# A change to a kernel

A Trainium2 kernel in raw Bass. Each change is traced through the code before it is run; then its result is given, and at the end why.

## The inputs

The reference program's inputs, by name, type and shape:

~~~text
x: float32 [8, 256, 128]
ctx_768: float32 [8, 256, 96]
L0_xattn_W_Q: float32 [128, 128]
L0_xattn_W_K: float32 [96, 128]
L0_xattn_W_V: float32 [96, 128]
L0_xattn_W_O: float32 [128, 128]
L0_xattn_ln_lat_g: float32 [128]
L0_xattn_ln_lat_b: float32 [128]
L0_xattn_ln_in_g: float32 [96]
L0_xattn_ln_in_b: float32 [96]
L0_ffn_W_r: float32 [128, 128]
L0_ffn_W_k: float32 [128, 128]
L0_ffn_W_v: float32 [128, 128]
L0_ffn_mu_r: float32 [128]
L0_ffn_mu_k: float32 [128]
L1_xattn_Wq: float32 [128, 128]
L1_xattn_bq: float32 [128]
L1_xattn_Wk: float32 [96, 128]
L1_xattn_bk: float32 [128]
L1_xattn_Wv: float32 [96, 128]
L1_xattn_bv: float32 [128]
L1_xattn_W1: float32 [128, 256]
L1_xattn_b1: float32 [256]
L1_xattn_W2: float32 [256, 128]
L1_xattn_b2: float32 [128]
L1_ffn_router_w: float32 [8, 128]
L1_ffn_w_gate: float32 [8, 256, 128]
L1_ffn_w_up: float32 [8, 256, 128]
L1_ffn_w_down: float32 [8, 128, 256]
L2_xattn_Wq: float32 [128, 128]
L2_xattn_bq: float32 [128]
L2_xattn_Wk: float32 [96, 128]
L2_xattn_bk: float32 [128]
L2_xattn_Wv: float32 [96, 128]
L2_xattn_bv: float32 [128]
L2_xattn_Wo: float32 [128, 128]
L2_xattn_bo: float32 [128]
L2_ffn_ln_g: float32 [128]
L2_ffn_ln_b: float32 [128]
L2_ffn_rW: float32 [128, 8]
L2_ffn_rb: float32 [8]
L2_ffn_W1: float32 [8, 128, 256]
L2_ffn_b1: float32 [8, 256]
L2_ffn_W2: float32 [8, 256, 128]
L2_ffn_b2: float32 [8, 128]
L3_xattn_ln1_g: float32 [128]
L3_xattn_ln1_b: float32 [128]
L3_xattn_ln2_g: float32 [96]
L3_xattn_ln2_b: float32 [96]
L3_xattn_Wq: float32 [128, 128]
L3_xattn_bq: float32 [128]
L3_xattn_Wk: float32 [96, 128]
L3_xattn_bk: float32 [128]
L3_xattn_Wv: float32 [96, 128]
L3_xattn_bv: float32 [128]
L3_xattn_Wo: float32 [128, 128]
L3_xattn_bo: float32 [128]
L3_ffn_gate_w: float32 [8, 128]
L3_ffn_w1: float32 [8, 128, 128]
L3_ffn_w2: float32 [8, 128, 128]
L3_ffn_w3: float32 [8, 128, 128]
L3_ffn_w1s: float32 [1, 128, 128]
L3_ffn_w2s: float32 [1, 128, 128]
L3_ffn_w3s: float32 [1, 128, 128]
~~~

## The kernel

This version passes the check below. Parts that the changes do not touch are left out, as marked.

~~~python
from contextlib import ExitStack
import concourse.bass as bass
from concourse import mybir
import numpy as np
F32 = mybir.dt.float32
BF16 = mybir.dt.bfloat16
ALU = mybir.AluOpType
ACT = mybir.ActivationFunctionType
AX = mybir.AxisListType.X
P = 128
B = 8
T = 256
D = 128
C = 96
NT = B * T // P
EPS = 1e-5
NBLK = 4
BLK = B * T // NBLK
# ... lines 19 to 27 left out
MAXROW = 96
# ... lines 29 to 42 left out
ATT = ("att0", "att1", "att2")
FLOWS = {"att0": ("att0", "att1"), "att2": ("att2",)}
# ... lines 45 to 58 stand in the diff
ALL_ATT = {s: (1, 8) for s in (*ATT, "att3")}
AT_ONCE = ("moe1", "moe2", "att3", "moe3")
# ... lines 61 to 63 left out
EVENTS = {
# ... lines 65 to 97 left out
    "mix_stats_taken": PER_MIX,
    "mix_moments_ready": PER_MIX,
    "mix_var_ready": PER_MIX,
    "mix_rstd_ready": PER_MIX,
# ... lines 102 to 109 stand in the diff
    "val_psum": PER_MIX,
    "val_ready": PER_MIX,
    "gated": PER_MIX,
    "mixed": PER_MIX,
# ... lines 114 to 136 left out
class Counts:
    def __init__(self):
        self.base = {}
        for name, stages in EVENTS.items():
            total = 0
# ... lines 142 to 157 left out
def build(nc, args, out):
    counts = Counts()
    done = counts.done
    with ExitStack() as ctx:
        def sb(name, shape, dt=F32):
            return ctx.enter_context(nc.sbuf_tensor(name, shape, dt))
        sem = {name: ctx.enter_context(nc.semaphore(name)) for name in EVENTS}
        loaded = {name: ctx.enter_context(nc.semaphore(f"loaded_{name}"))
# ... lines 166 to 170 left out
        rows_padded = ctx.enter_context(nc.semaphore("rows_padded"))
# ... lines 172 to 183 left out
        def par(stage, name, rows=P):
            at = 0
            for n, w in PACKS[stage]:
                if n == name:
                    return pack[stage][0:rows, at:at + w]
                at += w
            raise KeyError(name)
# ... lines 191 to 193 left out
        stats = sb("stats", [P, NT, 6])
        moments = sb("moments", [P, NT, 2])
        var_eps = sb("var_eps", [P, 2, NT])
        rstd = sb("rstd", [P, 2, NT])
        neghalf = sb("neghalf", [P, 2, NT])
        z = sb("z", [P, NT, D])
        zt = sb("zt", [P, B, 1 + T])
        ct = sb("ct", [C, 2, T])
        qk = sb("qk", [P, 2, T])
        qk_rest = sb("qk_rest", [P, 2, T])
# ... lines 204 to 210 stand in the diff
        exps = sb("exps", [P, RING, 2 * T])
        nd = sb("nd", [P, REGIONS, T])
        rden = sb("rden", [P, 2, 16])
        o = sb("o", [P, 2, D])
        ot = sb("ot", [P, T])
        hid = sb("hid", [P, 2, T])
# ... lines 217 to 221 left out
        wt = sb("wt", [E, B * T])
        gated = sb("gated", [P, 2, BLK])
# ... lines 224 to 230 stand in the diff
        mix_var = sb("mix_var", [P, 2])
        mix_rstd = sb("mix_rstd", [P, 2])
        v2 = exps[:, 0:2, :].rearrange("p r c -> p (r c)")[:, 0:3 * 2 * D].rearrange("p (i t c) -> p i t c", i=3, t=2)
# ... lines 234 to 239 left out
        ps = ctx.enter_context(nc.psum_tensor("ps", [P, 8, 512], F32))
        TURN, SIDE = 4, 7
        AV, ND = 5, 6
        def sub_heads(s):
# ... lines 244 to 255 stand in the diff
            return head_number(s, a, u) % RING
        def wait_ring(eng, s, a, u):
            g = head_number(s, a, u) - RING
            if g >= 0:
# ... lines 260 to 272 stand in the diff
                yield g - last, heads, p, m, a, d, n
# ... lines 274 to 296 stand in the diff
        def mix_step(flow, g):
            return [b if flow == "att0" and valid(b) else None for b in (g - 4, g - 5, g - 6)]
        def logits_at(s, tiles):
            bank = SIDE if tiles[0] in GROUPS[1] else 1 if s == "moe3" else 5
# ... lines 301 to 306 left out
            return 4 if s == "att3" and i == 3 else i
        def context_event(i):
# ... lines 309 to 316 stand in the diff
            value = done(name, stage, b, k)
            if isinstance(value, int) and value <= 0:
                return
            eng.wait_ge(sem[name], value)
# ... lines 321 to 338 left out
        def _(sp):
            xin = args["x"].rearrange("(n p) d -> p n d", p=P)
            cin = args["ctx"].rearrange("(n p) d -> p n d", p=P)
            sp.dma_start(x_sb[:, 0:2, :], xin[:, 0:2, :]).then_inc(loaded["x0"], 16)
            sp.dma_start(ctx_sb[:, 0:2, :], cin[:, 0:2, :]).then_inc(loaded["ctx0"], 16)
            for s in ("consts", "att0"):
                sp.dma_start(pack[s][:, :], args[s]).then_inc(loaded[s], 16)
            sp.dma_start(x_sb[:, 2:, :], xin[:, 2:, :]).then_inc(loaded["x"], 16)
            sp.dma_start(ctx_sb[:, 2:, :], cin[:, 2:, :]).then_inc(loaded["ctx"], 16)
# ... lines 348 to 352 left out
            for flow in FLOWS:
                for g, heads, (s, p), (sm, m), (sa, a), (sd, d), (sn, n) in steps_of(flow):
                    if valid(p):
                        nh, dh, i = H[s], D // H[s], buf(s, p)
# ... lines 357 to 405 left out
        def _(dve):
# ... lines 407 to 488 left out
            def residual(s, d):
# ... lines 490 to 497 left out
            def place_values(s, p):
                nh, dh = H[s], D // H[s]
# ... lines 500 to 505 left out
                wide = "p t (r i j) c -> p (t r) i j c"
# ... lines 507 to 516 left out
                last.then_inc(sem["v_ready"], 1)
            def beat(flow, step, u):
                tail, heads, (s, p), (sm, m), (sa, a), (sd, d), (sn, n) = step
                total, nxt = B * len(FLOWS[flow]), after(FLOWS[flow][-1])
# ... lines 521 to 562 stand in the diff
            def attention(flow):
                first = FLOWS[flow][0]
                nxt = after(FLOWS[flow][-1])
                dve.wait_ge(loaded[first], 16)
# ... lines 567 to 569 left out
                total = B * len(FLOWS[flow])
                for step in steps_of(flow):
                    tail, heads, (s, p), (sm, m), (sa, a), (sd, d), (sn, n) = step
                    f, f1, f2 = mix_step(flow, tail + total)
# ... lines 574 to 580 stand in the diff
                s = "ffn0"
                wait(dve, "x_updated", "att0", f)
# ... lines 583 to 590 left out
            def mix_apply_norm(f):
# ... lines 592 to 595 left out
                for t in range(2):
# ... lines 597 to 610 stand in the diff
                stats_all(s, 1, GROUPS[1])
                apply_all(s, 1, GROUPS[1])
                for step in range(B + 2):
# ... lines 614 to 627 left out
                    if valid(p):
# ... lines 629 to 631 left out
                        dve.tensor_tensor(v2[:, p % 3, :, :], ps[:, 1, 0:2 * D].rearrange("p (t c) -> p t c", t=2), bv,
                                          ALU.add).then_inc(sem["v_ready"], 1)
# ... lines 634 to 657 left out
                def chain(ins):
                    k = steps_taken.get(s, 0)
                    ins.then_inc(sem["route_steps"], 1)
                    wait(dve, "route_steps", s, 0, k)
                    steps_taken[s] = k + 1
# ... lines 663 to 820 left out
        def _(pool):
            pool.wait_ge(const_ready, 1)
            def make_rstd_all(s, g, tiles):
# ... lines 824 to 829 left out
                rows = 1
                if s == "moe2":
                    last = pool.tensor_scalar(var_eps[:, 1, ts], moments[:, ts, 1], 1.0, EPS, ALU.mult, ALU.add)
                    rows = 2
# ... lines 834 to 850 left out
            def add_bias(s, d):
                wait(pool, "mixed", "ffn0", 99) if s == "att1" and d == B - 1 else None
                wait(pool, "x_updated", s, d - 1)
                bo = par(s, "bo").unsqueeze(1).to_broadcast([P, 2, D])
                pool.tensor_tensor(xb[:, :, :], x_sb[:, 2 * d:2 * d + 2, :], bo, ALU.add).then_inc(sem["xb_ready"], 1)
            def split_max(s, m):
                nh = H[s]
# ... lines 858 to 864 stand in the diff
                wait(pool, "max_split", s, m, 1)
                pool.tensor_copy(parts[1], rest).then_inc(sem["max_split"], 1)
                wait(pool, "max_split", s, m, 2)
                pool.tensor_tensor(parts[2], rest, parts[1], ALU.subtract).then_inc(sem["max_ready"], 1)
            def pad_values():
# ... lines 870 to 873 left out
                for s in ("att0", "att1"):
                    n, dh = sub_heads(s), D // H[s]
                    for i in range(n):
                        for b in range(3):
                            to = values[H[s]][:, b, :, :, :].rearrange("p t (r i j) c -> p (t r) i j c", i=n, j=GROUP)
                            at = i * (STRIP // n) + dh
                            last = pool.memset(to[:, :, i, :, at:at + 1], 1.0)
                last.then_inc(values_padded, 1)
            def attention(flow):
# ... lines 883 to 886 left out
                total = B * len(FLOWS[flow])
                for tail, heads, (s, p), (sm, m), (sa, a), (sd, d), (sn, n) in steps_of(flow):
                    f, f1, f2 = mix_step(flow, tail + total)
                    if valid(d) and d == 0:
                        pool.wait_ge(loaded[sd], 16)
# ... lines 892 to 898 stand in the diff
                                .then_inc(sem["mix_var_ready"], 1)
# ... lines 900 to 906 left out
                        if u == 2 and valid(p):
# ... lines 908 to 910 left out
                            pool.tensor_tensor(qk_parts[:, 2:6:3, :], qk_rest[:, :, :], qk_parts[:, 1:6:3, :],
# ... lines 912 to 925 stand in the diff
                                .then_inc(sem["mixed"], 1)
                    if tail == 1:
                        make_rstd_all(nxt, 0, GROUPS[0])
                    if f1 is not None:
                        wait(pool, "gate_ready", "ffn0", f1)
                        wait(pool, "val_psum", "ffn0", f1 - 1)
                        pool.tensor_tensor(kact, krelu, krelu, ALU.mult).then_inc(sem["kact_ready"], 1)
            for s in STAGES:
# ... lines 934 to 937 left out
                pool.wait_ge(loaded[s], 16)
# ... lines 939 to 947 left out
        def _(act):
# ... lines 949 to 961 left out
            def copy_all(s, chunks=range(4)):
                if chunks[0] == 0:
                    act.wait_ge(loaded[s], 16)
# ... lines 965 to 974 left out
            def fill_stacks(i):
                rows = stack[i][64:MAXROW, 8:16, :, :].rearrange("p h a t -> p (h a t)").bitcast(F32)
# ... lines 977 to 979 left out
                nc.scalar.activation(ones, half, ACT.Copy, scale=-2.0 * TWO_ONES).then_inc(maxrow_ones, 1)
            def beat(flow, step, u):
                tail, heads, (s, p), (sm, m), (sa, a), (sd, d), (sn, n) = step
                total, nxt = B * len(FLOWS[flow]), after(FLOWS[flow][-1])
                f, f1, f2 = mix_step(flow, tail + total)
                if tail == 2 and u == 4:
# ... lines 986 to 1001 stand in the diff
                    nc.scalar.activation(krelu, ps[:, SIDE, 0:T], ACT.Relu)
                    nc.scalar.activation(tanh, ps[:, SIDE, T:2 * T], ACT.Tanh, scale=0.5)\
                        .then_inc(sem["gate_ready"], 1)
                for st, b, h in due(flow, step, u, "a", column_beats):
                    i = slot(st, b, h)
                    scale = float(D // H[st]) ** -0.5
                    wait(act, "cols_psum", st, b, h)
# ... lines 1009 to 1011 left out
                for st, b, r in due(flow, step, u, "a", region_beats):
                    wait(act, "av_done", st, b, (r + 1) * sub_heads(st) - 1)
# ... lines 1014 to 1027 stand in the diff
                        for c in range(2):
# ... lines 1029 to 1036 stand in the diff
                    wait(act, "qk_psum", s, p)
                    wait(act, "qkrest_ready", s, p - 1)
                    if s == "att0":
                        nc.scalar.activation(qk[:, :, :], ps[:, TURN, :].rearrange("p (a t) -> p a t", a=2),
                                             ACT.Copy).then_inc(sem["qk_ready"], 1)
# ... lines 1042 to 1047 left out
            def attention(flow):
                first = FLOWS[flow][0]
                nxt = after(FLOWS[flow][-1])
                act.wait_ge(loaded[first], 16)
                copy_turned(first, 0) if (first, 0) != EARLY else None
                total = B * len(FLOWS[flow])
                for step in steps_of(flow):
                    tail, heads, (s, p), (sm, m), (sa, a), (sd, d), (sn, n) = step
                    f, f1, f2 = mix_step(flow, tail + total)
                    if valid(n) and n == 0:
# ... lines 1058 to 1071 stand in the diff
                wait(act, "route_exp_in", s, 0, g)
                nc.scalar.activation(lg[:, ts, :], rt[0][:, ts, :], ACT.Exp).then_inc(sem["route_exp"], 1)
# ... lines 1074 to 1186 left out
        def _(pe):
# ... lines 1188 to 1244 left out
            def turn_o(s, d, bank):
# ... lines 1246 to 1249 left out
            def project_o(s, d, bank, at=0):
                wait(pe, "ot_ready", s, d)
                for t in range(2):
                    last = pe.matmul(ps[:, bank, at + t * D:at + (t + 1) * D], ot[:, t * P:(t + 1) * P], par(s, "wo"),
                                     start=True, stop=True)
                last.then_inc(sem["proj_psum"], 1)
            def rows(s, m, h):
# ... lines 1257 to 1263 stand in the diff
                                     st[0:MAXROW, h, 1, :], start=True, stop=True)
                last.then_inc(sem["rows_psum"], 1)
            def columns(s, a, h):
                st = stack[buf(s, a)]
                if h == 0:
                    pe.wait_ge(maxrow_in[buf(s, a)], maxrow_total(s, a))
                    pe.wait_ge(maxrow_ones, min(a + 1, 3) if s == "att0" else 3)
# ... lines 1271 to 1274 left out
                last.then_inc(sem["cols_psum"], 1)
            def averages(s, a, j):
                nh, n = H[s], sub_heads(s)
                r, i = j // n, j % n
                if j == 0:
                    wait(pe, "v_ready", s, a)
                if i == 0:
                    wait(pe, "nd_ready", s, a - 1, r)
                wait(pe, "exp_ready", s, a, GROUP * j + GROUP - 1)
                for kt in range(2):
                    for k in range(GROUP):
                        u = GROUP * j + k
                        last = pe.matmul(ps[STRIP * k:STRIP * (k + 1), AV, r * T:(r + 1) * T],
# ... lines 1288 to 1290 left out
                                         skip_group_check=True)
                last.then_inc(sem["av_done"], 1)
            def turn_max(s, m):
# ... lines 1294 to 1300 stand in the diff
                wait(pe, "nd_ready", s, d)
                wait(pe, "x_updated", s, d - 1)
                for t in range(2):
                    for r in range(REGIONS):
                        at = t * 2 * P + r * P
                        last = pe.transpose(ps[:, ND, at:at + P], nd[:, r, t * P:(t + 1) * P], ident)
                last.then_inc(sem["nd_psum"], 1)
            def beat(flow, step, u):
                tail, heads, (s, p), (sm, m), (sa, a), (sd, d), (sn, n) = step
                total, nxt = B * len(FLOWS[flow]), after(FLOWS[flow][-1])
                f, f1, f2 = mix_step(flow, tail + total)
                kv = ct[:, 0, :] if s == "att0" else ctxt_sb[:, p % B * T:(p % B + 1) * T]
                for st, b, h in due(flow, step, u, "a", column_beats):
                    columns(st, b, h)
                if u == 0 and valid(p):
                    wait(pe, "zt_ready", s, p)
# ... lines 1317 to 1340 stand in the diff
                        wait(pe, "val_ready", "ffn0", f2) if f2 is not None else None
                        wait(pe, "ot_ready", st, b)
                        for c in range(2):
                            last = pe.matmul(ps[:, TURN, c * T:(c + 1) * T], par(st, "w1")[:, c * P:(c + 1) * P],
                                             ot[:, :], start=True, stop=True)
# ... lines 1346 to 1365 stand in the diff
                            for c in range(2):
# ... lines 1367 to 1374 stand in the diff
                    wait(pe, "val_ready", "ffn0", f2) if f2 is not None else None
                    wait(pe, "mix_zt_ready", "ffn0", f1) if f1 is not None else None
                    turn(sn, n)
                if tail == 2 and u == 3:
                    wait(pe, "max_done", FLOWS[flow][-1], 99)
# ... lines 1380 to 1388 stand in the diff
                first = FLOWS[flow][0]
                nxt = after(FLOWS[flow][-1])
                pe.wait_ge(loaded[first], 16)
                turn(first, 0) if (first, 0) != EARLY else None
                total = B * len(FLOWS[flow])
                for step in steps_of(flow):
                    tail, heads, (s, p), (sm, m), (sa, a), (sd, d), (sn, n) = step
                    f, f1, f2 = mix_step(flow, tail + total)
                    if valid(p) and p == 0:
                        pe.wait_ge(loaded[s], 16)
                        if s == "att1":
                            pe.wait_ge(loaded["ctxt"], 16)
                    if f1 == 0:
                        pe.wait_ge(loaded["ffn0"], 16)
# ... lines 1403 to 1577 left out
        rows = np.arange(D).reshape(REGIONS, n, GROUP, D // H[s])
# ... lines 1579 to 1599 left out
    got["att1"] = {**att("att1", n), "bv": np.tile(row(f[n + "bv"]), (1, 2)), "w1": f[n + "W1"][averages_order("att1")], "b1": f[n + "b1"].reshape(2, P).T,
                   "w2": f[n + "W2"].reshape(2, P, D).transpose(1, 0, 2).reshape(P, 2 * D), "bo": row(f[n + "b2"])}
# ... lines 1602 to 1621 left out
        at = 0
# ... lines 1623 to 1642 left out
~~~

## The check

Each version is built for the chip and then run in the instruction-level simulator with its race detector on. The run must end, and the outputs must be finite and agree with the reference within bounds. A version can fail by a data race, a semaphore race, a deadlock, NaN or inf, wrong values, a read of memory that it has not written, or a refusal by the build. The simulator fills memory that was never written with NaN and refuses most reads of bytes that still belong to an earlier tile.

## Change 1, to the kernel above

~~~diff
--- before.py
+++ after.py
@@ -45,14 +45,20 @@
 EARLY = ("att2", 0)
 EARLY_BEATS = [(), (), (), (0, 1), (2, 3), (4, 5), (6,), (7,)]
 MOE = ("moe1", "moe2", "moe3")
-FIRST_ROWS = 1
-ROW_SLOTS = {"att0": 5, "att1": 11, "att2": 5}
+ROW_BEATS = {8: [1, 2, 3, 4, 4, 5, 5, 6], 16: [1 + u for u in range(16)]}
+MAX_CHAIN = {8: (0, 2, 2), 16: (0, 2, 2)}
 RING = 8
 GROUP = 4
 STRIP = P // GROUP
 REGIONS = 2
-COL_BEAT = 2
-GROUP_BEAT = COL_BEAT + 5
+COL_BEAT = {8: 3, 16: 5}
+GROUP_LAG = 5
+VALUE_BEAT = 4
+PLACE_BEAT = {8: 5, 16: 7}
+MIX_BEATS = {"stats": (5, 5), "rstd": (6, 6), "norm": (7, 10), "turn": (3, 3), "turned": (4, 4), "rk": (6, 10), "gate": (7, 11),
+             "gated": (5, 6), "mixed": (6, 7)}
+CHAIN = ("turn", "finish", "turn_o", "ot", "proj", "hid", "proj2", "residual")
+CHAIN_BEATS = {8: (1, 2, 4, 5, 6, None, None, 7), 16: (1, 2, 4, 5, 6, 7, 8, 9)}
 H = HEADS
 PER_BATCH = {s: (1, 8) for s in ATT}
 PER_MIX = {"ffn0": (1, 8)}
@@ -102,8 +108,7 @@
     "mix_z_ready": PER_MIX,
     "mix_zt_psum": PER_MIX,
     "mix_zt_ready": PER_MIX,
-    "diff_ready": PER_MIX,
-    "mix_ready": PER_MIX,
+    "mix_scaled": {"ffn0": (2, 1)},
     "rk_psum": PER_MIX,
     "gate_ready": PER_MIX,
     "kact_ready": PER_MIX,
@@ -204,7 +209,8 @@
         qk_parts = sb("qk_parts", [P, 6, T], BF16)
         values = {n: sb(f"values{n}", [P, 3, 2, n, STRIP]) for n in (8, 16)}
         stack = [sb(f"stack{i}", [P, 16, 2, T], BF16) for i in range(3)]
-        negmax = sb("negmax", [P, 2, 16])
+        negmax_of = [sb(f"negmax{i}", [P, 2, 16]) for i in range(2)]
+        negmax = negmax_of[0]
         negmax_rest = sb("negmax_rest", [P, 2, 16])
         negmax_parts = sb("negmax_parts", [P, 2, 48], BF16)
         maxt = sb("maxt", [48, T], BF16)
@@ -224,7 +230,8 @@
         ht = sb("ht", [P, 2, 2, BLK])
         late = stack[0][:, :, :, :].rearrange("p h a t -> p (h a t)").bitcast(F32).rearrange("p (n t) -> p n t", t=BLK)
         scale_sb, zs = late[:, 0:2, :], late[:, 2:4, :]
-        mixd, mixr, mixk, tanh, krelu, kact, val, gv = (ht[:, i // 4, (i // 2) % 2, (i % 2) * T:(i % 2 + 1) * T]
+        mix_w = {n: sb(f"mix_w{n}", [P, 2, P]) for n in ("wk", "wr")}
+        tanh, krelu, kact, val, gv, _, _, _ = (ht[:, i // 4, (i // 2) % 2, (i % 2) * T:(i % 2 + 1) * T]
                                                        for i in range(8))
         mix_stats = sb("mix_stats", [P, 2, 6])
         mix_moments = sb("mix_moments", [P, 2, 2])
@@ -244,12 +251,10 @@
             return H[s] // (GROUP * REGIONS)
         def turned_view(s):
             return ps[:, ND, :].rearrange("p (t h w) -> p t h w", t=2, w=STRIP // sub_heads(s))
-        def rows_at(s, u):
-            n, span = H[s], ROW_SLOTS[s]
-            i = u - FIRST_ROWS
-            return range(i * n // span, (i + 1) * n // span) if 0 <= i < span else range(0)
-        def last_rows(s):
-            return FIRST_ROWS + ROW_SLOTS[s] - 1
+        def row_beats(s):
+            return ROW_BEATS[H[s]]
+        def max_chain(link):
+            return lambda s: [row_beats(s)[-1] + MAX_CHAIN[H[s]]["split turn copy".split().index(link)]]
         def head_number(s, a, u):
             return B * sum(H[t] for t in ATT[:ATT.index(s)]) + a * H[s] + u
         def slot(s, a, u):
@@ -260,13 +265,15 @@
                 eng.wait_ge(sem["av_done"], g // GROUP + 1)
         def buf(s, b):
             return (B * ATT.index(s) + b) % 3
-        def steps_of(flow):
+        def batch_at(flow, g):
             stages = FLOWS[flow]
             last = B * len(stages)
-            def at(g):
-                if g < 0:
-                    return stages[0], g
-                return (stages[g // B], g % B) if g < last else (stages[-1], B + g - last)
+            if g < 0:
+                return stages[0], g
+            return (stages[g // B], g % B) if g < last else (stages[-1], B + g - last)
+        def steps_of(flow):
+            last = B * len(FLOWS[flow])
+            at = lambda g: batch_at(flow, g)
             for g in range(last + 4):
                 p, m, a, d, n = (at(g - lag) for lag in (0, 1, 2, 3, -1))
                 heads = max([H[s] for s, b in (m, a, d) if valid(b)], default=8)
@@ -274,23 +281,26 @@
         def heads_at(flow, tail):
             return next((step[1] for step in steps_of(flow) if step[0] == tail), 0)
         def due(flow, step, u, role, beats):
-            tail, heads = step[0], step[1]
-            k = "pmad".index(role) + 2
-            length = heads_at(flow, tail - 1)
-            now, late = step[k], (step[k + 1] if role != "d" else (step[5][0], step[5][1] - 1))
-            if role == "d" and step[5] == ("att1", 0):
-                late = ("att0", B - 1)
-            for (s, b), first, shift in ((late, length, length), (now, 0, 0)):
-                if valid(b):
-                    for i, at in enumerate(beats(s)):
-                        if at >= first and at - shift == u and (first or at < heads):
-                            yield s, b, i
+            tail, total = step[0], B * len(FLOWS[flow])
+            lag, at = "pmad".index(role), 0
+            for back in range(3):
+                if back:
+                    at += heads_at(flow, tail - back)
+                s, b = batch_at(flow, tail + total - lag - back)
+                if not valid(b):
+                    continue
+                for i, k in enumerate(beats(s)):
+                    if k == at + u and (back == 0 and k < step[1] or back and at <= k):
+                        yield s, b, i
         def group_beats(s):
-            return [GROUP * j + GROUP_BEAT for j in range(H[s] // GROUP)]
+            return [GROUP * j + COL_BEAT[H[s]] + GROUP_LAG for j in range(H[s] // GROUP)]
         def column_beats(s):
-            return [COL_BEAT + u for u in range(H[s])]
-        def after_columns(k):
-            return lambda s: [region_beats(s)[-1] + k - H[s]]
+            return [COL_BEAT[H[s]] + u for u in range(H[s])]
+        def chain(link):
+            def beats(s):
+                k = CHAIN_BEATS[H[s]][CHAIN.index(link)]
+                return [] if k is None or (s != "att1" and link in ("hid", "proj2")) else [region_beats(s)[-1] + k - H[s]]
+            return beats
         def region_beats(s):
             per = H[s] // GROUP // REGIONS
             return [k + 1 for k in group_beats(s)[per - 1::per]]
@@ -309,8 +319,11 @@
             return 4 + i if i else 3
         def wt_bank(s, i):
             return (2, 3, SIDE, SIDE)[i] if s == "moe3" else SIDE
-        def at_beat(heads, narrow, wide):
-            return wide if heads == 16 else narrow
+        def mix_at(what, heads):
+            return MIX_BEATS[what][heads == 16]
+        def batch_before(s, b, back):
+            n = B * ATT.index(s) + b - back
+            return (ATT[n // B], n % B) if n >= 0 else None
         def valid(b):
             return 0 <= b < B
         def wait(eng, name, stage, b, k=None):
@@ -521,42 +534,39 @@
                 f, f1, f2 = mix_step(flow, tail + total)
                 if u == 0 and valid(n):
                     take_stats(sn, n, sn == "att0")
-                if u == at_beat(heads, 4, 4) and f is not None:
+                if u == mix_at("stats", heads) and f is not None:
                     mix_take_stats(f)
-                if valid(m):
-                    for h in rows_at(sm, u):
-                        wait(dve, "rows_psum", sm, m, h)
-                        dve.tensor_reduce(negmax[:, :, h:h + 1].rearrange("p t h -> p (t h)"),
-                                          ps[:, h % 2, :].rearrange("p (t k) -> p t k", t=2),
-                                          AX, ALU.max, negate=True).then_inc(sem["max_done"], 1)
-                for st, b, _ in due(flow, step, u, "d", after_columns(2)):
+                for st, b, h in due(flow, step, u, "m", row_beats):
+                    wait(dve, "rows_psum", st, b, h)
+                    if h == 0:
+                        before_b = batch_before(st, b, 2)
+                        wait(dve, "max_ready", *before_b) if before_b else None
+                    dve.tensor_reduce(negmax_of[b % 2][:, :, h:h + 1].rearrange("p t h -> p (t h)"),
+                                      ps[:, h % 2, :].rearrange("p (t k) -> p t k", t=2),
+                                      AX, ALU.max, negate=True).then_inc(sem["max_done"], 1)
+                for st, b, _ in due(flow, step, u, "d", chain("finish")):
                     finish(st, b)
                 if valid(p) and u == 1:
-                    if s == "att1" and p < 3:
-                        wait(dve, "cols_psum", s, p - 3)
-                        dve.memset(stack[buf(s, p)][64:MAXROW, 0:8, 1, :].bitcast(F32), 0.0).then_inc(rows_padded, 1)
                     wait(dve, "qk_ready", s, p)
                     if total + tail > 0 or flow == "att2":
                         prev_s, prev_b = (s, p - 1) if p else (ATT[ATT.index(s) - 1], B - 1)
                         dve.wait_ge(stack_in[buf(prev_s, prev_b)], stack_total(prev_s, prev_b))
                     dve.tensor_copy(qk_parts[:, 0:6:3, :], qk[:, :, :]).then_inc(sem["qk0_ready"], 1)
-                if f is not None and u == at_beat(heads, 7, 9):
+                if f is not None and u == mix_at("norm", heads):
                     mix_apply_norm(f)
-                if f1 is not None and u == at_beat(heads, 5, 6):
-                    mix_tokens(f1)
-                if valid(p) and u == 5:
+                if valid(p) and u == PLACE_BEAT[heads]:
                     place_values(s, p)
-                if f2 is not None and u == 5:
+                if f2 is not None and u == mix_at("gated", heads):
                     wait(dve, "val_ready", "ffn0", f2)
                     wait(dve, "mixed", "ffn0", f2 - 1)
                     wait(dve, "gate_ready", "ffn0", f2)
                     dve.scalar_tensor_tensor(out=gv, in0=tanh, scalar=1.0, in1=val, op0=ALU.add, op1=ALU.mult)\
                         .then_inc(sem["gated"], 1)
-                for st, b, _ in due(flow, step, u, "d", lambda s: after_columns(8 if s == "att1" else 6)(s)):
+                for st, b, _ in due(flow, step, u, "d", chain("residual")):
                     residual(st, b)
                 if valid(n) and u == heads - 4:
                     apply_norm(sn, n, sn == "att0")
-                if tail == 1 and u == 3:
+                if tail == 1 and u == 6:
                     stats_all(nxt, 0, GROUPS[0])
                 if tail == 2 and u == 1:
                     apply_all(nxt, 0, GROUPS[0])
@@ -574,7 +584,7 @@
                     if valid(n) and n == 0:
                         dve.wait_ge(loaded[sn], 16)
                     if f == 0:
-                        dve.wait_ge(loaded["ffn0"], 16)
+                        scale_mix_weights()
                     for u in range(heads) if (s, p) != EARLY else ():
                         beat(flow, step, u)
             def mix_take_stats(f):
@@ -597,14 +607,15 @@
                     last = dve.tensor_scalar(z[:, 2 + t, :], x_sb[:, 2 * f + t, :], mix_moments[:, t, 0:1],
                                              mix_rstd[:, t:t + 1], ALU.subtract, ALU.mult)
                 last.then_inc(sem["mix_z_ready"], 1)
-            def mix_tokens(f):
-                s = "ffn0"
-                wait(dve, "diff_ready", s, f)
-                wait(dve, "rk_psum", s, f - 1)
-                for name, mix in (("muk", mixk), ("mur", mixr)):
-                    last = dve.scalar_tensor_tensor(out=mix, in0=mixd, scalar=par(s, name), in1=zt[:, 1, 0:T],
-                                                    op0=ALU.mult, op1=ALU.add)
-                last.then_inc(sem["mix_ready"], 1)
+            def scale_mix_weights():
+                dve.wait_ge(loaded["ffn0"], 16)
+                for n, mu in (("wk", "muk"), ("wr", "mur")):
+                    last = dve.tensor_scalar(mix_w[n][:, 1, :], par("ffn0", n), par("ffn0", mu), None, ALU.mult)
+                last.then_inc(sem["mix_scaled"], 1)
+                wait(dve, "mix_scaled", "ffn0", 0, 0)
+                for n in ("wk", "wr"):
+                    last = dve.tensor_tensor(mix_w[n][:, 0, :], par("ffn0", n), mix_w[n][:, 1, :], ALU.subtract)
+                last.then_inc(sem["mix_scaled"], 1)
             def single_head():
                 s = "att3"
                 dve.wait_ge(loaded[s], 16)
@@ -858,7 +869,7 @@
                 wait(pool, "max_done", s, m)
                 wait(pool, "maxt_psum", s, m - 1)
                 parts = [negmax_parts[:, :, j * nh:(j + 1) * nh] for j in range(3)]
-                whole, rest = negmax[:, :, 0:nh], negmax_rest[:, :, 0:nh]
+                whole, rest = negmax_of[m % 2][:, :, 0:nh], negmax_rest[:, :, 0:nh]
                 pool.tensor_copy(parts[0], whole).then_inc(sem["max_split"], 1)
                 wait(pool, "max_split", s, m, 0)
                 pool.tensor_tensor(rest, whole, parts[0], ALU.subtract).then_inc(sem["max_split"], 1)
@@ -892,7 +903,7 @@
                     for u in range(heads):
                         if u == 0 and valid(n):
                             make_rstd(sn, n, sn == "att0")
-                        if u == 5 and f is not None:
+                        if u == mix_at("rstd", heads) and f is not None:
                             wait(pool, "mix_moments_ready", "ffn0", f)
                             wait(pool, "mix_z_ready", "ffn0", f - 1)
                             pool.tensor_scalar(mix_var[:, :], mix_moments[:, :, 1], 1.0, EPS, ALU.mult, ALU.add)\
@@ -912,14 +923,12 @@
                                                ALU.subtract).then_inc(sem["qk2_ready"], 1)
                         if u == 3 and valid(d) and sd != "att0":
                             add_bias(sd, d)
-                        if u == 4 and f1 is not None:
-                            wait(pool, "mix_zt_ready", "ffn0", f1)
-                            wait(pool, "mix_ready", "ffn0", f1 - 1)
-                            pool.tensor_tensor(mixd, zt[:, 1, 1:1 + T], zt[:, 1, 0:T], ALU.subtract)\
-                                .then_inc(sem["diff_ready"], 1)
-                        if valid(m) and u == last_rows(sm):
-                            split_max(sm, m)
-                        if u == 6 and f2 is not None:
+                        if u == 5 and valid(p) and s == "att1" and p < 3:
+                            wait(pool, "cols_psum", s, p - 3)
+                            pool.memset(stack[buf(s, p)][0:MAXROW, 0:8, 1, :].bitcast(F32), 0.0).then_inc(rows_padded, 1)
+                        for st, b, _ in due(flow, (tail, heads), u, "m", max_chain("split")):
+                            split_max(st, b)
+                        if u == mix_at("mixed", heads) and f2 is not None:
                             wait(pool, "gated", "ffn0", f2)
                             xs = x_sb[:, 2 * f2:2 * f2 + 2, :]
                             pool.tensor_tensor(xs, xs, gv.rearrange("p (t c) -> p t c", t=2), ALU.add)\
@@ -986,16 +995,16 @@
                     copy_all(nxt, range(2))
                 if tail == 2 and u == 7:
                     copy_all(nxt, range(2, 3))
-                if u == 3 and f1 is not None:
+                if u == mix_at("turned", heads) and f1 is not None:
                     wait(act, "mix_zt_psum", "ffn0", f1)
-                    wait(act, "mix_ready", "ffn0", f1 - 1)
+                    wait(act, "rk_psum", "ffn0", f1 - 1)
                     nc.scalar.activation(zt[:, 1, 1:1 + T], ps[:, TURN, 0:T], ACT.Copy)\
                         .then_inc(sem["mix_zt_ready"], 1)
-                if u == 3 and f2 is not None:
+                if u == mix_at("turned", heads) and f2 is not None:
                     wait(act, "val_psum", "ffn0", f2)
                     wait(act, "gated", "ffn0", f2 - 1)
                     nc.scalar.activation(val, ps[:, TURN, T:2 * T], ACT.Copy, scale=0.5).then_inc(sem["val_ready"], 1)
-                if u == at_beat(heads, 7, 9) and f1 is not None:
+                if u == mix_at("gate", heads) and f1 is not None:
                     wait(act, "rk_psum", "ffn0", f1)
                     wait(act, "gated", "ffn0", f1 - 1)
                     wait(act, "kact_ready", "ffn0", f1 - 1)
@@ -1014,14 +1023,14 @@
                     wait(act, "nd_psum", st, b - 1)
                     nc.scalar.activation(nd[:, r, :], ps[:, AV, r * T:(r + 1) * T], ACT.Copy)\
                         .then_inc(sem["nd_ready"], 1)
-                for st, b, _ in due(flow, step, u, "d", after_columns(4)):
+                for st, b, _ in due(flow, step, u, "d", chain("ot")):
                     wait(act, "ot_psum", st, b)
                     if st == "att1" and b > 0:
                         wait(act, "hid_psum", st, b - 1)
                     else:
                         wait(act, "proj_psum", st, b - 1)
                     nc.scalar.activation(ot[:, :], ps[:, ND, 0:T], ACT.Copy).then_inc(sem["ot_ready"], 1)
-                for st, b, _ in due(flow, step, u, "d", after_columns(6)):
+                for st, b, _ in due(flow, step, u, "d", chain("hid")):
                     if st == "att1":
                         wait(act, "hid_psum", st, b)
                         wait(act, "proj_psum", st, b - 1)
@@ -1029,8 +1038,8 @@
                             last = nc.scalar.activation(hid[:, c, :], ps[:, TURN, c * T:(c + 1) * T], ACT.Relu,
                                                         bias=par(st, "b1")[:, c:c + 1])
                         last.then_inc(sem["hid_ready"], 1)
-                if valid(m) and u == last_rows(sm) + 2:
-                    copy_max(flow, step)
+                for st, b, _ in due(flow, step, u, "m", max_chain("copy")):
+                    copy_max(st, b)
                 if valid(n) and u == heads - 2 and (s, p) != EARLY:
                     copy_turned(sn, n)
                 if u == 0 and valid(p):
@@ -1058,14 +1067,13 @@
                         act.wait_ge(loaded[sn], 16)
                     for u in range(heads) if (s, p) != EARLY else ():
                         beat(flow, step, u)
-            def copy_max(flow, step):
-                tail, heads, (s, p), (sm, m) = step[:4]
-                wait(act, "maxt_psum", sm, m)
-                if tail + B * len(FLOWS[flow]) > 1 or flow == "att2":
-                    prev_s, prev_b = (sm, m - 1) if m else (ATT[ATT.index(sm) - 1], B - 1)
+            def copy_max(s, m):
+                wait(act, "maxt_psum", s, m)
+                if (s, m) != ("att0", 0):
+                    prev_s, prev_b = (s, m - 1) if m else (ATT[ATT.index(s) - 1], B - 1)
                     act.wait_ge(maxrow_in[buf(prev_s, prev_b)], maxrow_total(prev_s, prev_b))
-                rows = 3 * H[sm]
-                nc.scalar.activation(maxt[0:rows, :], ps[0:rows, 0, 0:T // 2].bitcast(BF16), ACT.Copy)\
+                rows = 3 * H[s]
+                nc.scalar.activation(maxt[0:rows, :], ps[0:rows, SIDE, T:T + T // 2].bitcast(BF16), ACT.Copy)\
                     .then_inc(sem["maxt_ready"], 1)
             def route_exp(s, g):
                 ts = slice(GROUPS[g][0], GROUPS[g][-1] + 1)
@@ -1257,7 +1265,6 @@
                 st = stack[buf(s, m)]
                 if h == 0:
                     pe.wait_ge(stack_in[buf(s, m)], stack_total(s, m))
-                    wait(pe, "maxt_ready", s, m - 1)
                 wait(pe, "max_done", s, m, h - 2)
                 for t in range(2):
                     last = pe.matmul(ps[:, h % 2, t * T:(t + 1) * T], st[0:MAXROW, h, 0, t * P:(t + 1) * P],
@@ -1294,7 +1301,7 @@
                 wait(pe, "max_ready", s, m)
                 rows_of = 3 * H[s]
                 for t in range(2):
-                    last = pe.transpose(ps[0:rows_of, 0, t * 64:(t + 1) * 64].bitcast(BF16),
+                    last = pe.transpose(ps[0:rows_of, SIDE, T + t * 64:T + (t + 1) * 64].bitcast(BF16),
                                         negmax_parts[:, t, 0:rows_of], ident16[:, :])
                 last.then_inc(sem["maxt_psum"], 1)
             def turn_averages(s, d):
@@ -1317,24 +1324,24 @@
                     pe.matmul(ps[:, qk_bank(s, p), 0:T], par(s, "wq"), zt[:, 0, 1:1 + T], start=True, stop=True)
                     pe.matmul(ps[:, qk_bank(s, p), T:2 * T], par(s, "wk", C), kv, start=True, stop=True)\
                         .then_inc(sem["qk_psum"], 1)
-                for st, b, _ in due(flow, step, u, "d", after_columns(1)):
+                for st, b, _ in due(flow, step, u, "d", chain("turn")):
                     turn_averages(st, b)
-                for st, b, _ in due(flow, step, u, "d", after_columns(3)):
+                for st, b, _ in due(flow, step, u, "d", chain("turn_o")):
                     turn_o(st, b, ND)
-                if u == 2 and (f1 is not None or f2 is not None):
+                if u == mix_at("turn", heads) and (f1 is not None or f2 is not None):
                     wait(pe, "qk_ready", s, p)
-                if u == 2 and f2 is not None:
+                if u == mix_at("turn", heads) and f2 is not None:
                     wait(pe, "kact_ready", "ffn0", f2)
                     for t in range(2):
                         last = pe.matmul(ps[:, TURN, T + t * D:T + (t + 1) * D], kact[:, t * P:(t + 1) * P],
                                          par("ffn0", "wv"), start=True, stop=True)
                     last.then_inc(sem["val_psum"], 1)
-                if u == 2 and f1 is not None:
+                if u == mix_at("turn", heads) and f1 is not None:
                     wait(pe, "mix_z_ready", "ffn0", f1)
                     for t in range(2):
                         last = pe.transpose(ps[:, TURN, t * P:(t + 1) * P], z[:, 2 + t, :], ident)
                     last.then_inc(sem["mix_zt_psum"], 1)
-                for st, b, _ in due(flow, step, u, "d", after_columns(5)):
+                for st, b, _ in due(flow, step, u, "d", chain("proj")):
                     if st == "att1":
                         wait(pe, "qk_ready", s, p)
                         wait(pe, "mix_zt_ready", "ffn0", f1) if f1 is not None else None
@@ -1346,20 +1353,26 @@
                         last.then_inc(sem["hid_psum"], 1)
                     else:
                         project_o(st, b, ND, 2 * D)
-                if u == 4 and valid(p):
+                if u == VALUE_BEAT and valid(p):
+                    wait(pe, "maxt_ready", sa, a)
                     for t in range(2):
                         last = pe.matmul(ps[:, SIDE, t * D:(t + 1) * D], kv[:, t * P:(t + 1) * P],
                                          par(s, "wv", C), start=True, stop=True)
                     last.then_inc(sem["v_psum"], 1)
-                if u == at_beat(heads, 6, 8) and f1 is not None:
-                    wait(pe, "mix_ready", "ffn0", f1)
+                if u == mix_at("rk", heads) and f1 is not None:
+                    wait(pe, "mix_scaled", "ffn0", 0)
+                    wait(pe, "mix_zt_ready", "ffn0", f1)
                     wait(pe, "v_ready", s, p)
-                    pe.matmul(ps[:, SIDE, 0:T], par("ffn0", "wk"), mixk, start=True, stop=True)
+                    for now in range(2):
+                        pe.matmul(ps[:, SIDE, 0:T], mix_w["wk"][:, now, :], zt[:, 1, now:now + T],
+                                  start=(now == 0), stop=(now == 1), skip_group_check=True)
                     for t in range(2):
-                        last = pe.matmul(ps[:, SIDE, T + t * D:T + (t + 1) * D], mixr[:, t * P:(t + 1) * P],
-                                         par("ffn0", "wr"), start=True, stop=True)
+                        for now in range(2):
+                            last = pe.matmul(ps[:, SIDE, T + t * D:T + (t + 1) * D],
+                                             zt[:, 1, now + t * P:now + (t + 1) * P], mix_w["wr"][:, now, :],
+                                             start=(now == 0), stop=(now == 1), skip_group_check=True)
                     last.then_inc(sem["rk_psum"], 1)
-                for st, b, _ in due(flow, step, u, "d", after_columns(7)):
+                for st, b, _ in due(flow, step, u, "d", chain("proj2")):
                     if st == "att1":
                         wait(pe, "hid_ready", st, b)
                         for t in range(2):
@@ -1367,8 +1380,14 @@
                                 last = pe.matmul(ps[:, ND, (2 + t) * D:(3 + t) * D], hid[:, c, t * P:(t + 1) * P],
                                                  par(st, "w2")[:, c * P:(c + 1) * P], start=(c == 0), stop=(c == 1))
                         last.then_inc(sem["proj_psum"], 1)
-                if valid(m) and u == last_rows(sm) + 2:
-                    turn_max(sm, m)
+                for st, b, _ in due(flow, step, u, "m", max_chain("turn")):
+                    if u < VALUE_BEAT:
+                        wait(pe, "v_ready", sm, m)
+                        wait(pe, "gate_ready", "ffn0", f2) if f2 is not None else None
+                    else:
+                        wait(pe, "v_ready", s, p)
+                        wait(pe, "gate_ready", "ffn0", f1) if f1 is not None else None
+                    turn_max(st, b)
                 if valid(n) and u == heads - 2 and (s, p) != EARLY:
                     wait(pe, "qk_ready", s, p)
                     wait(pe, "hid_ready", sd, d) if sd == "att1" else None
@@ -1380,9 +1399,8 @@
                     turn_all(nxt, range(2))
                 if tail == 2 and u == 5:
                     turn_all(nxt, range(2, 3))
-                if valid(m):
-                    for h in rows_at(sm, u):
-                        rows(sm, m, h)
+                for st, b, h in due(flow, step, u, "m", row_beats):
+                    rows(st, b, h)
                 for st, b, j in due(flow, step, u, "a", group_beats):
                     averages(st, b, j)
             def attention(flow):
~~~

### Trace

1. Hunks in order.
 - Constants: beat tables per head count (`ROW_BEATS`, `COL_BEAT`, `CHAIN_BEATS`, `MIX_BEATS`).
 - Events: `diff_ready` and `mix_ready` go, `mix_scaled` (2,1) comes.
 - SBUF: `negmax_of` doubled, `mix_w` added, `ht` slices renumbered.
 - Helpers: `batch_at`, `due` with two steps of spill, `chain`, `max_chain`.
 - DVE: reductions via `due`, `scale_mix_weights`, later statistics.
 - Pool: the pad memset moves here, at u=5 on rows 0:96; `diff` is gone.
 - ACT: `copy_max` reads SIDE.
 - PE: `turn_max` goes from bank 0 to SIDE columns T..T+128, `rows` loses its `maxt_ready` wait, and rk accumulates two products.

2. Does `due` lose or double a beat? Width 8, columns 3..10: 3..7 run in the a step, 8..10 appear with back=1 at u=0..2. Width 16, columns 5..20: 5..15, then u=0..4. Step g=9 is 16 wide and holds att0 batch 7: beats 3..10 all run there, while batch 6 (its a step g=8 was 8 wide) ran its tail at u=0..2. At g=10 back=1 has at=16, so att0 adds nothing. No duplicate.

3. Does the chain fit? Eight heads: groups 8,12; regions 9,13; relative to d the chain is turn 6, finish 7, turn_o 9, ot 10, proj 11, residual 12, thus next step u=1..4. Sixteen: groups 10,14,18,22; regions 15,23; chain 8,9,11,12,13,14,15,16. The last residual spills to g=last+3, which `range(last + 4)` includes. `turn_averages` of the next batch waits for `x_updated` of the one before, closing ND reuse.

4. `negmax_of[b % 2]`: batch b overwrites b-2's values. DVE waits `max_ready` for `batch_before(st, b, 2)`. Pool's split runs at beat 6, or at 16 (u=0 of the next step), both before b's first reduction. Parity continues over att0 7, att1 0. No cycle, since the awaited split is a step old.

5. Rows without `maxt_ready`: bank 0 held the turned maxima before; they now sit in SIDE, so the wait has nothing left to protect. `max_done` at h-2 still holds banks 0 and 1 between PE writes and DVE reads, and reaches into the previous batch for h=0.

6. SIDE has three users in these beats: v (PE write, DVE read), rk (PE write, ACT read), turned maxima (PE write, ACT read). The Trainium skill's PSUM page makes disjoint columns of one bank a collision too. Turn falls at 8 or 18, thus u=0 or u=2 of the next step. There PE waits `v_ready` of `sm, m` (last step's p) and `gate_ready` of f2 (last step's f1). v at u=4 waits `maxt_ready` of a, which is exactly the batch turned. rk at 6 or 10 waits `v_ready` of p. Every PE write follows the prior reader.
 At g=17, sm,m is (att1, 8), an index past the end; other lines pass 99, so `done` is used that way already, though its body is left out.

7. Deadlock over the later copy? ACT copies batch m's maxima one step later than before. PE's `rows` at u=1 needs `stack_in` of m, which SP issues. SP's printed loop begins with `if valid(p):`, so stack DMAs of step g stand ahead of a maxrow DMA of m, if that is the left-out order. Then the maxrow DMA waits for the copy at g+1 u=0 or 2, which needs only stacks already issued. Columns at beat 3 or 5 come after. The rest of SP's loop is unseen.

8. ACT/PE within a beat: at width 8, u=0, PE writes q/k then turns maxima; ACT copies maxima then q/k. PE waits for no `qk_ready` between the two. At 16, beat 14: PE's `turn` waits `hid_ready`, which ACT issues before `copy_turned`. Averages wait for exps of earlier beats (8 after 6; 10 after 8). No cycle.

9. Value placement: batch p takes p-3's slot; p-3's last averages run at u=4 (width 8) or 6 (width 16), placement at 5 or 7. PE in between does not wait for this placement, as rk is at 6 or 10; at width 8, beat 6 follows DVE's 5.

10. Mix arithmetic. Before: mu*(cur-prev)+prev. Now `mix_w[n][:, 1, :]` = W*mu with `zt[:, 1, 1:1+T]`, and slot 0 = W-W*mu with `zt[:, 1, 0:T]`. Equal. mu is per partition, the contraction axis. DVE waits `mix_scaled` 1 between multiply and subtract; PE waits with k absent, read as both. Three kinds of groups share SIDE, but each finishes before the next start, so a cleared written-bit hurts no open sum. ACT overwrites `zt` only after `rk_psum` of f1-1, replacing the removed `mix_ready`. Operands are fp32 SBUF, legal.

11. Remaining mix buffers: `krelu` is rewritten after `kact_ready`, `tanh` and `val` after `gated`, `gv` after `mixed`, `kact` after `val_psum`. TURN writes at u=3 follow `qk_ready`; `turn(n)` waits for `val_ready` and `mix_zt_ready`.

12. The pad memset. It was rows 64:96 on DVE ahead of `qk0_ready`; it is now rows 0:96 on Pool at u=5, after `qk2_ready`. Rows 0..63 are written by SP's stack DMAs. Do those wait for `rows_padded`? PE's printed `rows` waits for `stack_in` and not for `rows_padded`, so in the passing code the pad likely reaches PE through SP. That suggests SP waits before issuing the DMAs, in the left-out lines. If it waited only between DMAs, the memset would race. The previous reader is closed by `wait(pool, "cols_psum", s, p - 3)`: those columns are issued by u=2 or 4, so Pool at 5 is not stuck. fp32 memset from partition 0 over 96 rows is legal.

13. Flow ends: `stats_all` at tail 1 moves to u=6, after the residual of batch 5 at u=4 for att2. `turn_all` still follows `max_done` 99. SBUF grows by 128 bytes for negmax plus 2 KiB for `mix_w`; the total cannot be formed. Whether a left-out line still calls `at_beat` or `last_rows` cannot be seen.

14. Weighing: nothing printed fails. The riskiest new access is the memset of rows 0:96 against SP's stack DMAs; it rests on SP's `rows_padded` wait, inferred from PE having no such wait. Next is SIDE, closed by the `v_ready`, `gate_ready` and `maxt_ready` waits. A race would be the likeliest failure; the forecast is a pass.

Verdict before the run: it passes the check (chance of passing: 72 in 100).

### Result

The version passed the check.

## Why change 1 passed

A near version deadlocked:

~~~text
DeadlockException: Deadlock detected!
simulate(): machine quiescent with 24 timeline(s) still parked — deadlock:
  core 0 I-118: parked on SemWait { wait: SyncWait { sync_type: semaphore, id: 127, ant_name: Some("maxt_ready"), wait_mode: sem_ge_imm, wait_value: Some(4), wait_reg: None }, receive_overhead_ns: 0 }
  core 0 I-3927: parked on SemWait { wait: SyncWait { sync_type: semaphore, id: 137, ant_name: Some("mix_moments_ready"), wait_mode: sem_ge_imm, wait_value: Some(1), wait_reg: None }, receive_overhead_ns: 35 }
[cut]
~~~

From that version to this one (the hunks that bear on the fault; 13 others are left out):

~~~diff
--- before.py
+++ after.py
@@ -52,7 +52,10 @@
 STRIP = P // GROUP
 REGIONS = 2
-COL_BEAT = {8: 5, 16: 5}
+COL_BEAT = {8: 3, 16: 5}
 GROUP_LAG = 5
 VALUE_BEAT = 4
+PLACE_BEAT = {8: 5, 16: 7}
+MIX_BEATS = {"stats": (5, 5), "rstd": (6, 6), "norm": (7, 10), "turn": (3, 3), "turned": (4, 4), "rk": (6, 10), "gate": (7, 11),
+             "gated": (5, 6), "mixed": (6, 7)}
 CHAIN = ("turn", "finish", "turn_o", "ot", "proj", "hid", "proj2", "residual")
 CHAIN_BEATS = {8: (1, 2, 4, 5, 6, None, None, 7), 16: (1, 2, 4, 5, 6, 7, 8, 9)}
@@ -317,6 +320,6 @@
         def wt_bank(s, i):
             return (2, 3, SIDE, SIDE)[i] if s == "moe3" else SIDE
-        def at_beat(heads, narrow, wide):
-            return wide if heads == 16 else narrow
+        def mix_at(what, heads):
+            return MIX_BEATS[what][heads == 16]
         def batch_before(s, b, back):
             n = B * ATT.index(s) + b - back
@@ -532,5 +535,5 @@
                 if u == 0 and valid(n):
                     take_stats(sn, n, sn == "att0")
-                if u == at_beat(heads, 4, 4) and f is not None:
+                if u == mix_at("stats", heads) and f is not None:
                     mix_take_stats(f)
                 for st, b, h in due(flow, step, u, "m", row_beats):
~~~

The easiest place to break is the DVE queue at the step where `mix_step` first gives `f` = 0, g = 4. `mix_take_stats` opens with `wait(dve, "x_updated", "att0", f)`. The residual that updates x is issued by the same DVE program.

With `COL_BEAT` 3, an eight-head stage has groups at 8, 12 and regions at 9, 13. The residual beat is 13 + 7 - 8 = 12, so batch 0 runs it at u=4 of g=4. `"stats": (5, 5)` comes one beat later. The same margin holds for batch 5 at g=9, a 16-wide step entered from an 8-wide one.

The near version had `COL_BEAT` 5 and `u == at_beat(heads, 4, 4)`. Its regions were 11, 15 and its residual beat 14, that is u=6 of g=4, behind a wait at u=4. DVE then waits for its own later instruction.

The message fits: `mix_moments_ready` is parked at 1, the first mix batch. `maxt_ready` at 4 likely concerns att0 batch 3, whose row maxima a stopped DVE cannot finish. The lines of the message that are shown do not name the parked DVE wait, so the link from `maxt_ready` to it is likely. The deciding rule comes from the code: an in-order DVE program reaches the residual only after the earlier wait.

On a chip. No chip run of this version is shown, and a pass in the simulator leaves that open.

The trace in hindsight. The forecast was right, but the deciding place was not examined. Step 3 computed the needed number, "residual 12, thus next step u=1..4", which recounts correctly, yet never set u=4 against the `x_updated` wait in `mix_take_stats` at u=5. Step 11 covers the other mix buffers and skips the statistics.



Steps 7 and 12 rested on left-out lines: the order of SP's DMAs, and an SP wait on `rows_padded` inferred from PE's lack of one. The passing run settles, for the simulator, the doubts over that memset, over SIDE and over leftover names such as `at_beat`. It does not show which unseen line orders the memset.

To carry over. When beat tables in an in-order schedule move, compute for each engine the beat where it waits on an event and the beat where it issues that event's own producer, including spill into the next step, and check that the producer comes first.
